# A change to a kernel

A Trainium2 kernel in raw Bass. Each change is traced through the code before it is run; then its result is given, and at the end why.

## The inputs

The reference program's inputs, by name, type and shape:

~~~text
x: float32 [4, 1024, 256]
ctx_1024: float32 [4, 154, 256]
g_xattn: float32 [1]
g_ffn: float32 [1]
L0_xattn_wq: float32 [16, 256, 16]
L0_xattn_bq: float32 [16, 16]
L0_xattn_wk: float32 [16, 256, 16]
L0_xattn_bk: float32 [16, 16]
L0_xattn_wv: float32 [16, 256, 16]
L0_xattn_bv: float32 [16, 16]
L0_xattn_wo: float32 [256, 256]
L0_xattn_bo: float32 [256]
L0_ffn_router_w: float32 [256, 16]
L0_ffn_expert_bias: float32 [16]
L0_ffn_shared_w1: float32 [1, 256, 1024]
L0_ffn_shared_w2: float32 [1, 256, 1024]
L0_ffn_shared_w3: float32 [1, 1024, 256]
L0_ffn_routed_w1: float32 [16, 256, 256]
L0_ffn_routed_w2: float32 [16, 256, 256]
L0_ffn_routed_w3: float32 [16, 256, 256]
~~~

## The kernel

This version passes the check below. Parts that the changes do not touch are left out, as marked.

~~~python
from contextlib import ExitStack
import concourse.bass as bass
from concourse import mybir
F32 = mybir.dt.float32
F32R = mybir.dt.float32r
I32 = mybir.dt.int32
U32 = mybir.dt.uint32
ALU = mybir.AluOpType
ACT = mybir.ActivationFunctionType
AX = mybir.AxisListType.X
P = 128
QUAD = 32
CHUNK_TILES = 4
CH = CHUNK_TILES * P
# ... lines 15 to 77 left out
    if kind in ("ST", "SA", "SE", "SF"):
        return "S"
    if kind in ("PV", "PV3", "VB"):
# ... lines 81 to 85 left out
    if kind in ("W0", "W1", "Q0", "Q1", "RT"):
        return "M"
    if kind in ("CT", "KB", "N0", "N1", "X0", "XX", "C0", "C1", "MT"):
        return "T"
    return None
def bank_table(chunks, ring):
    table, last, turn = {}, {}, 0
    for q in range(-2, chunks + 1):
        for kind, u in step_events(q, chunks, "PE"):
            bank = bank_of(q, kind)
# ... lines 96 to 103 left out
def flamingo_block(nc, x, ctx_in, g_xattn, g_ffn, wq, bq, wk, bk, wv, bv, wo, bo,
                   router_w, expert_bias, sw1, sw2, sw3, rw1, rw2, rw3, out):
    B, SQ, D = x.shape
    SK = ctx_in.shape[1]
    H, _, HD = wq.shape
    KC = D // P
# ... lines 110 to 114 left out
    T = B * SQ
    NT, NCH = T // P, T // CH
# ... lines 117 to 119 left out
    KW = 2 * KP + HALF
    HV = HD + 1
    SCALE = float(HD) ** -0.5
    E, _, RH = rw1.shape
    SH = sw1.shape[2]
    HT = SH // P
    assert SQ == 2 * CH and D == 2 * P and P < SK <= P + QUAD and HD == 16 and H == 16
    x_t = x.rearrange("b (c p t) d -> p (b c) t d", p=P, t=CHUNK_TILES)
# ... lines 128 to 136 left out
    def over(host, at, name, shape, dt=F32):
        return nc.alloc_sbuf_tensor_at(name, shape, dt, offset=place[host] + 4 * at)
    def sem(name):
        return keep.enter_context(nc.semaphore(name))
    TOPK = 2
    TILES = (TOPK * T - E) // P + E
    TILES += TILES % 2
# ... lines 144 to 150 stand in the diff
    def chunk_tiles(q):
        return bass.ds(q * CHUNK_TILES, CHUNK_TILES)
    dve_holds, pool_holds, sp_holds = sem("dve_holds"), sem("pool_holds"), sem("sp_holds")
    x_sb = sbuf("x_sb", [P, NT, D])
    x_chunks = x_sb[:].rearrange("p (c t) d -> p c t d", t=CHUNK_TILES)
    xn2_rows = nc.dram_tensor("xn2_rows", [P, NT, D], F32, kind="Internal").ap()
    xn2T_cols = nc.dram_tensor("xn2T_cols", [P, KC, T], F32, kind="Internal").ap()
    key_rows = nc.dram_tensor("key_rows", [2, PAIRS, QUAD, B, 2 * KP], F32, kind="Internal").ap()
    value_rows = nc.dram_tensor("value_rows", [B, SK - P, H, HD + 1], F32, kind="Internal").ap()
    query_rows = nc.dram_tensor("query_rows", [NCH, 2, PAIRS, QUAD, CH], F32, kind="Internal").ap()
    hot = sbuf("hot", [P, NT, TOPK, E])
    hots = sbuf("hots", [P, NT, E])
    gate = sbuf("gate", [P, NT, TOPK])
    shared_w_loaded = sem("shared_w_loaded")
    ident = sbuf("ident", [P, P])
# ... lines 166 to 170 left out
    with ExitStack() as st:
        def sb(name, shape, dt=F32):
            return sbuf(name, shape, dt, st)
        def ps(name, banks=1):
            return st.enter_context(nc.psum_tensor(name, [P, banks * CH], F32))
        q_st = [sb(f"q_st{i}", [ROWS + 2, PAIRS, CH], F32R) for i in range(2)]
        s12_hi = over("q_st0", 0, "s12_hi", [P, KC, 2, SH], F32R)
        s3_hi = over("q_st1", 0, "s3_hi", [P, HT, D], F32R)
        s12_lo = over("shared_w", 0, "s12_lo", [P, KC, 2, SH], F32R)
# ... lines 180 to 218 left out
        no_home = sb("no_home", [P, TILES, 2], I32)
# ... lines 220 to 229 left out
        def bank(q, kind, u=0):
# ... lines 231 to 283 left out
        def keys_of(p):
            first = p * KW
# ... lines 286 to 290 left out
        with nc.Block() as block:
            @block.sync
            def _(sp):
# ... lines 294 to 297 left out
                def load_x(first, last, done):
                    sp.dma_start(x_chunks[:, first:last], x_t[:, first:last]).then_inc(done, 16)
# ... lines 300 to 335 left out
                def load_remaining_values(b):
                    after(sp, pv_done, 8 * b)
                    sp.wait_ge(v_stored, 16 * (b + 1))
                    for j in range(4):
                        at = HALF * (j // 2) + 2 * (RP - REM) * (j // 2) + j % 2
                        first = 8 * (j // 2) + j % 2
                        sp.dma_start(v_rem[at:at + 2 * REM - 1:2, :, QUAD * j:QUAD * j + HV],
                                     value_rows[b, :, first:first + 7:2, :]).then_inc(v_loaded, 16)
# ... lines 344 to 355 left out
                def step(q):
                    n, e, r = q + 1, q + 2, q - 1
                    for kind, u in step_events(q, NCH, "SP"):
# ... lines 359 to 380 left out
                        if kind == "TO":
                            sp.wait_ge(xn2T_ready, 2 * q)
                            sp.dma_start(xn2T_cols[:, :, r * CH:(r + 1) * CH], xn2T[:]).then_inc(xn2T_stored, 16)
                        if kind == "ZS":
                            count = TILES // NCH // len(BACK["ZS"])
                            first = q * (TILES // NCH) + u * count
# ... lines 387 to 413 left out
            def _(pool):
                g = nc.gpsimd
                count = [0]
                def const(ins):
                    ins.then_inc(consts_done, 1)
                    count[0] += 1
                    pool.wait_ge(consts_done, count[0])
                def select(ap, pattern, base, mult):
                    const(g.affine_select(out=ap, in_=ap, compare_op=ALU.not_equal, fill=1.0, base=base,
                                          pattern=pattern, channel_multiplier=mult))
                const(g.memset(ident[:], 0.0))
                select(ident[:], [[-1, P]], 0, 1)
                assert count[0] == IDENT
                const(g.memset(minus_half[:], -0.5))
                const(g.memset(ones_rows[:], 0.0))
                select(ones_rows[:, 0:2 * KP].rearrange("r (n i) -> r n i", i=2), [[0, KP], [-1, 2]], 0, 1)
                for i in range(2):
# ... lines 431 to 437 stand in the diff
                const(g.memset(v_main[:, :, :, HD:HV], 1.0))
                const(g.memset(v_rest[:, :, HD:HV], 1.0))
                const(g.memset(v_rem[:], 0.0))
                assert count[0] == CONSTS
                def route_step(r, u):
                    t = chunk_tiles(r)
                    pool.wait_ge(route, r * ROUTE + u)
                    if u == 2:
                        last = g.tensor_tensor(sel[:], score[:], bias_sb[:].rearrange(
                            "p (o e) -> p o e", o=1).to_broadcast([P, 4, E]), ALU.add)
                    if u == 7:
                        last = g.tensor_tensor(hots[:, t, :], hot[:, t, 0, :], hot[:, t, 1, :], ALU.add)
                    if u == 8:
                        pool.wait_ge(homes_cleared, 16)
                        last = g.tensor_tensor(gated[:], hot[:, t], score[:].rearrange(
                            "p t (o e) -> p t o e", o=1).to_broadcast([P, 4, TOPK, E]), ALU.mult)
                    if u == 10:
                        last = g.tensor_tensor(gate[:, t, :], gate[:, t, :], tg[:, 1:2].rearrange(
                            "p (t k) -> p t k", t=1).to_broadcast([P, 4, TOPK]), ALU.mult)
                    last.then_inc(route, 1)
                def pad_keys(b):
                    pool.wait_ge(kf_ready, 3 * (b + 1))
                    g.tensor_copy(kf[:, 0, SK:KP], kf[:, 0, SK - 1:SK].to_broadcast([P, KP - SK])).then_inc(kf_padded, 1)
                    g.tensor_copy(kf[:, 1, 0:RP - REM], kf[:, 1, RP - REM:RP - REM + 1].to_broadcast([P, RP - REM])
                                  ).then_inc(kf_padded, 1)
                def step(q):
                    n, e, r = q + 1, q + 2, q - 1
                    for kind, u in step_events(q, NCH, "POOL"):
                        if kind == "P1":
# ... lines 467 to 470 left out
                            g.tensor_tensor(nb[:], nm[:], rstd[:], ALU.mult).then_inc(rstd_ready, 1)
                        if kind == "P2":
# ... lines 473 to 476 left out
                            g.tensor_tensor(nb2[:], nm2[:], rstd2[:], ALU.mult).then_inc(rstd2_ready, 1)
# ... lines 478 to 491 left out
            def _(act):
# ... lines 493 to 502 left out
                def keep_context(b):
                    act.wait_ge(ctxT_done, b + 1)
                    s.copy(ctxT[:, :, b, :], bank(min(b, 1) - 2, "CT", b)[:, 0:2 * SK].rearrange("p (c k) -> p c k", c=2)).then_inc(ctxT_ready, 1)
# ... lines 506 to 529 left out
                def step(q):
# ... lines 531 to 534 left out
                    for kind, u in step_events(q, NCH, "ACT"):
# ... lines 536 to 557 left out
                        if kind in ("Q0", "Q1"):
# ... lines 559 to 563 left out
                            s.activation(qh[:, c, :], bank(q, kind)[:], ACT.Identity, bias=bq_sb[:, c:c + 1]).then_inc(qh_ready, 1)
# ... lines 565 to 581 left out
                        if kind == "ST":
# ... lines 583 to 585 left out
                            s.activation(probs[:, g % 2, i, :], bank(q, "ST", u)[:], ACT.Exp, scale=SCALE).then_inc(probs_ready, 1)
# ... lines 587 to 606 left out
            def _(dve):
                v = nc.vector
                dve.wait_ge(consts_done, IDENT)
                v.reduce_sum(mask_sum[:], ident[:].rearrange("p (n d) -> p n d", d=HD), AX).then_inc(mask_step, 1)
                dve.wait_ge(mask_step, 1)
                v.reduce_sum(head_mask[:], mask_sum[:].rearrange("p (j i) -> p i j", i=2), AX).then_inc(mask_step, 1)
# ... lines 613 to 638 left out
                def moments(q, st_, mv_, ve_, nm_, step_sem, ve_read):
# ... lines 640 to 646 left out
                    v.tensor_scalar(ve_[:], mv_[:, :, 1], EPS, None, ALU.add).then_inc(step_sem, 1)
# ... lines 648 to 681 left out
                def divide(q, g):
# ... lines 683 to 688 left out
                    v.tensor_tensor(
# ... lines 690 to 692 left out
                        ALU.mult).then_inc(ctxn_ready, 1)
                def step(q):
                    n, e, r = q + 1, q + 2, q - 1
                    if q == 0:
                        dve.wait_ge(tg_ready, 1)
                        dve.wait_ge(rest_loaded, N_REST)
                        v.tensor_scalar(bo_sb[:], bo_sb[:], tg[:, 0:1], None, ALU.mult).then_inc(bo_ready, 1)
                    for kind, u in step_events(q, NCH, "DVE"):
# ... lines 701 to 708 left out
                        if kind in ("W0", "W1"):
# ... lines 710 to 714 left out
                            v.scalar_tensor_tensor(two, M[:].rearrange("p (t d) -> p t d", t=2), tg[:, 0:1],
                                                   two, ALU.mult, ALU.add).then_inc(att_ready, 1)
# ... lines 717 to 724 left out
                        if kind in ("Q0", "Q1"):
                            c = int(kind[1])
                            dve.wait_ge(qh_ready, 2 * e + c + 1)
                            v.scalar_tensor_tensor(ql[:, c, :], bank(q, kind)[:], bq_sb[:, c:c + 1], qh[:, c, :].bitcast(F32),
                                                   ALU.add, ALU.subtract).then_inc(ql_ready, 1)
                        if kind in ("SA", "SE", "SF"):
# ... lines 731 to 735 left out
                            v.reduce_max(mx[:, t, :, p], bank(q, kind, u)[:, 0:2 * SK].rearrange(
                                "p (k i) -> p i k", i=2), AX).then_inc(sa_read, 1)
# ... lines 738 to 754 left out
            def _(pe):
                mm, turn = nc.tensor.matmul, nc.tensor.transpose
# ... lines 757 to 837 left out
                def step(q):
                    n, e, r = q + 1, q + 2, q - 1
                    for kind, u in step_events(q, NCH, "PE"):
# ... lines 841 to 898 left out
                        if kind == "ST":
# ... lines 900 to 905 left out
                            if i < 4:
                                p = group_pairs(g)[i // 2]
                                first = keys_of(p)[0] + i % 2
                                last = mm(into, keys[:, first:first + 2 * P - 1:2], q_st[q % 3][:, p, :],
                                          start=True, stop=True)
                            else:
                                for p in group_pairs(g):
                                    first = keys_of(p)[1]
# ... lines 914 to 924 left out
                        if kind == "CT":
                            turn_context(u, bank(q, kind, u))
                        if kind == "KB":
                            project_keys(u, bank(q, kind, u))
# ... lines 929 to 932 left out
    with ExitStack() as st:
        def sb(name, shape, dt=F32):
            return sbuf(name, shape, dt, st)
        def ps(name):
            return st.enter_context(nc.psum_tensor(name, [P, CH], F32))
        TILE_TURNS = 6
        YS = 4
        MAX_TILES = T // P
        NR = RH // P
        x_rows = slots_x
        shared_hi = sb("shared_hi", [P, KC * 2 * SH + HT * D])
        assert place["shared_hi"] == place["q_st0"]
        act_all = sb("act_all", [P, 8, CH])
        w12 = sb("w12", [P, E, KC, 2 * RH])
        w3 = sb("w3", [P, E, NR, D])
        w12_lo = over("w12", 0, "w12_lo", [P, E, KC, 2 * RH], F32R)
        w12_hi = over("shared_w", 0, "w12_hi", [P, E, KC, 2 * RH], F32R)
        assert place["act_all"] + 4 * 8 * CH == place["shared_w"] + 4 * E * KC * 2 * RH
        expert_words = KC * 2 * RH
# ... lines 952 to 958 stand in the diff
                             for i in range(2)] for name, part, dt in (("xT", 0, F32), ("xT_hi", 1, F32R), ("xT_lo", 0, F32R)))
        act_s, act_hi, act_lo = ([over("act_all", (4 * part + i) * CH, f"{name}{i}", [P, CH], dt) for i in range(4)]
                                 for name, part, dt in (("act_s", 0, F32), ("act_hi", 1, F32R), ("act_lo", 0, F32R)))
        iota_p = sb("iota_p", [P, MAX_TILES])
        iota_t = sb("iota_t", [1, TILES])
        before = sb("before", [P, P])
        ones = sb("ones", [P, P])
        warm = sb("warm", [P, 2])
        home = sb("home", [P, NT], I32)
        N = NT * E
# ... lines 969 to 974 stand in the diff
        tmp, rank = (scratch[:, at + i * N:at + (i + 1) * N].rearrange("p (t e) -> p t e", e=E) for i in (3, 4))
        xs = [sb(f"xs{i}", [P, D]) for i in range(2)]
        hid = [sb(f"hid{i}", [P, D]) for i in range(2)]
        ys = [over("before", 0, "ys0", [P, D]), sb("ys1", [P, D])]
        ys += [over("x_sb", (i + 1) * D, f"ys{2 + i}", [P, D]) for i in range(YS - 2)]
        xsT_hi, xsT_lo = ([over("hot", (2 * part + i) * D, f"{name}{i}", [P, KC, P], F32R) for i in range(2)]
                          for part, name in enumerate(("xsT_hi", "xsT_lo")))
        hidT = [over("hots", i * D, f"hidT{i}", [P, NR, P]) for i in range(2)]
        assert TOPK * NT * E >= 4 * D and NT * E >= 2 * D and place["ones"] == place["before"] + 4 * P and D == 2 * P
        count_e, pad_e, end_e = sb("count_e", [P, E]), sb("pad_e", [P, E]), sb("end_e", [P, E])
        shift_e = sb("shift_e", [P, E])
        slot_f = sb("slot_f", [P, NT, TOPK])
# ... lines 987 to 993 stand in the diff
        tile_home = [sb(f"tile_home{i}", [P, 1], I32) for i in range(YS)]
        EARLY = 2 * CHUNK_TILES * D // (KC * 2 * RH)
# ... lines 996 to 1006 stand in the diff
        steps = sem("steps")
        ranks_done, ranks_kept = sem("ranks_done"), sem("ranks_kept")
        slots_ready = sem("slots_ready")
        tiles_ready = sem("tiles_ready")
# ... lines 1011 to 1016 left out
        homes_loaded, home_ready = sem("homes_loaded"), sem("home_ready")
        rows_placed = [sem(f"rows_placed{i}") for i in range(2)]
        xs_loaded = [sem(f"xs_loaded{i}") for i in range(2)]
        xsT_hi_ready = sem("xsT_hi_ready")
        xs_turned, xsT_ready = sem("xs_turned"), sem("xsT_ready")
        up_done, sil_ready, hid_ready = sem("up_done"), sem("sil_ready"), sem("hid_ready")
        hid_turned, hidT_ready = sem("hid_turned"), sem("hidT_ready")
# ... lines 1024 to 1031 stand in the diff
            with eng.Fori(0, turns) as j:
                for i in range(turn):
                    step(j * turn + first + i, (first + i) % 4)
            for t in range(first + turns * turn, last):
                step(t, t % 4)
# ... lines 1037 to 1042 left out
        with nc.Block() as block:
            @block.sync
            def _(sp):
                for i in range(2):
                    sp.dma_start(xT[i][:], xn2T_cols[:, :, i * CH:(i + 1) * CH]).then_inc(xT_loaded[i], 16)
                for i in range(2):
                    sp.dma_start(rows[i], xn2_rows[:, i * CHUNK_TILES:(i + 1) * CHUNK_TILES, :]
                                 ).then_inc(rows_loaded[i], 16)
                def load_w12(experts):
                    for kc in range(KC):
                        for u, w in enumerate((rw1, rw2)):
                            sp.dma_start(w12[:, experts, kc, u * RH:(u + 1) * RH],
                                         w[experts, kc * P:(kc + 1) * P, :].rearrange("e p n -> p e n")
                                         ).then_inc(w12_loaded, 16)
                def load_w3(experts):
                    for r in range(NR):
                        sp.dma_start(w3[:, experts, r, :],
                                     rw3[experts, r * P:(r + 1) * P, :].rearrange("e p n -> p e n")
# ... lines 1061 to 1071 stand in the diff
                        sp.wait_ge(h_done, HT * (c - 1))
                        sp.dma_start(xT[i][:], xn2T_cols[:, :, c * CH:(c + 1) * CH]).then_inc(xT_loaded[i], 16)
                        if c >= 3:
                            store_base(c - 3)
# ... lines 1076 to 1078 left out
                for c in range(NCH - 3, NCH - 1):
                    sp.wait_ge(h_done, HT * (c + 2))
                    store_base(c)
                for i in range(2):
# ... lines 1083 to 1089 stand in the diff
                load_w3(slice(LATE, E))
                store_base(NCH - 1)
# ... lines 1092 to 1109 stand in the diff
                count = [0]
                def const(ins):
                    ins.then_inc(iotas_done, 1)
                    count[0] += 1
                    pool.wait_ge(iotas_done, count[0])
                fl = dict(allow_small_or_imprecise_dtypes=True)
                const(g.iota(home[:].rearrange("p (c t) -> p c t", t=CHUNK_TILES),
                             pattern=[[CH, NCH], [1, CHUNK_TILES]], base=0, channel_multiplier=CHUNK_TILES))
                const(g.iota(iota_p[:], pattern=[[P, MAX_TILES]], base=0, channel_multiplier=0, **fl))
# ... lines 1119 to 1124 stand in the diff
                                      pattern=[[1, P]], channel_multiplier=-1))
                assert count[0] == IOTAS
                pool.wait_ge(slots_ready, 1)
                def place(c, i, j):
                    after(pool, rows_placed[i], j * N_SCATTER)
                    pool.sem_inc(pool_holds, 1)
                    g.tensor_copy(idx[i][:], slot[:, chunk_tiles(c), :]).then_inc(idx_ready, 1)
                    g.tensor_copy(home_now[i][:, :, :, 0], home[:, chunk_tiles(c)].rearrange(
                        "p (t o) -> p t o", o=1).to_broadcast([P, CHUNK_TILES, TOPK])).then_inc(idx_ready, 1)
# ... lines 1134 to 1136 left out
                    pool.sem_inc(pool_holds, 1)
                    for t in range(CHUNK_TILES):
                        for k in range(TOPK):
                            at_slot = bass.IndirectOffsetOnAxis(ap=idx[i][:, t, k:k + 1], axis=0)
                            pool.indirect_dma_start(out=x_rows, out_offset=at_slot, in_=rows[i][:, t, :],
                                                    in_offset=None).then_inc(rows_placed[i], 16)
                            pool.indirect_dma_start(out=slot_home, out_offset=at_slot, in_=home_now[i][:, t, k, :],
# ... lines 1144 to 1149 left out
                def store_tile(t, i):
                    first = isinstance(t, int) and t < YS + 2
                    if not first:
                        prior = pool.value_load(tile_wait[0:1, bass.ds(t, 1)], min_val=16, max_val=16 * (TILES // YS))
                    pool.wait_ge(home_ready, t + 1)
                    pool.wait_ge(ys_ready, t + 1)
                    if first and t >= 1:
                        pool.wait_ge(ys_stored[(t - 1) % YS], 16 * ((t - 1) // YS + 1))
                    if not first:
                        pool.wait_ge(ys_stored[(i - 2) % YS], (t - 2 - (i - 2) % YS) * (16 // YS) + 16)
                        pool.sem_inc(pool_holds, 1)
# ... lines 1161 to 1175 stand in the diff
                run_tiles(pool, YS + 2, TILES, store_tile, 2 * YS)
            @block.scalar
            def _(act):
                s = nc.scalar
# ... lines 1180 to 1183 left out
                def keep_ranks():
                    act.wait_ge(ranks_done, 1)
                    s.copy(rank[:], bank[4][:].rearrange("p (t e) -> p t e", e=E)).then_inc(ranks_kept, 1)
                    s.copy(total[:], bank[5][:].rearrange("p (t e) -> p e t", e=E)).then_inc(ranks_kept, 1)
                def shared(c, i):
                    for m in range(HT):
                        n = c * HT + m
                        if m == 0 and isinstance(c, int) and c == 0:
# ... lines 1192 to 1194 left out
                        after(act, act_used, n - 3)
                        s.activation(act_s[m % 4][:], bank[m % 2][:], ACT.Silu).then_inc(silu_ready, 1)
                        act.wait_ge(prod_ready, n + 1)
                        s.copy(act_hi[m % 4][:], act_s[m % 4][:]).then_inc(act_hi_ready, 1)
                        if m == 3 and not (isinstance(c, int) and c == NCH - 1):
                            high_xT(c + 1, 1 - i)
                run_chunks(act, shared)
                act.wait_ge(w12_loaded, 16 * 4 * KC)
                act.wait_ge(h_done, NCH * HT)
                for n, e in enumerate(split_order):
# ... lines 1205 to 1216 stand in the diff
                    act.wait_ge(up_done, t + 1)
                    after(act, hid_turned, t - 1)
                    s.activation(hid[i][:], bank[2 + i][:, 0:RH], ACT.Silu).then_inc(sil_ready, 1)
                turn_in(0, 0)
# ... lines 1221 to 1229 left out
                run_tiles(act, 4, TILES, tile_step)
                silu(TILES - 1, 1)
            @block.vector
            def _(dve):
                v = nc.vector
                done = [0]
                def then(ins):
                    done[0] += 1
                    ins.then_inc(steps, 1)
                    dve.wait_ge(steps, done[0])
                def over_e(ap):
                    return ap.rearrange("p (o e) -> p o e", o=1).to_broadcast([P, NT, E])
                def count_tokens():
                    then(v.tensor_tensor_scan(upto[:].rearrange("p e t -> p (e t)"), total[:].rearrange("p e t -> p (e t)"),
                                              zero_row, 0.0, ALU.add, ALU.add))
                    then(v.tensor_copy(end_e[:], upto[:, :, NT - 1]))
                    then(v.tensor_copy(count_e[:, 0:1], end_e[:, 0:1]))
                    then(v.tensor_tensor(count_e[:, 1:E], end_e[:, 1:E], end_e[:, 0:E - 1], ALU.subtract))
                def count_tiles():
                    cmp = tmp[:].rearrange("p t e -> p (t e)").rearrange("p (e n) -> p e n", e=E)
                    then(v.tensor_tensor(cmp, count_e[:].rearrange("p (e o) -> p e o", o=1).to_broadcast([P, E, MAX_TILES]),
                                         iota_p[:].rearrange("p (o n) -> p o n", o=1).to_broadcast([P, E, MAX_TILES]),
                                         ALU.is_gt))
                    then(v.reduce_sum(pad_e[:], cmp, AX))
                    then(v.tensor_tensor(shift_e[:], count_e[:], end_e[:], ALU.subtract))
                    then(v.tensor_tensor_scan(end_e[:], pad_e[:], zero_row[:, 0:E], 0.0, ALU.add, ALU.add))
                    then(v.tensor_tensor(pad_e[:], end_e[:], pad_e[:], ALU.subtract))
                    then(v.scalar_tensor_tensor(shift_e[:], pad_e[:], float(P), shift_e[:], ALU.mult, ALU.add))
                def place_tokens():
                    then(v.tensor_tensor(upto[:], upto[:], total[:], ALU.subtract))
                    then(v.tensor_tensor(tmp[:], rank[:], upto[:].rearrange("p e t -> p t e"), ALU.add))
                    then(v.tensor_tensor(tmp[:], tmp[:], over_e(shift_e[:]), ALU.add))
                def pick_slots():
                    for k in range(TOPK):
                        then(v.tensor_tensor(total[:].rearrange("p e t -> p (e t)").rearrange("p (t e) -> p t e", e=E),
                                             hot[:, :, k, :], tmp[:], ALU.mult))
                        then(v.reduce_sum(slot_f[:, :, k], total[:].rearrange("p e t -> p (e t)").rearrange(
                            "p (t e) -> p t e", e=E), AX))
                    v.tensor_copy(slot[:], slot_f[:]).then_inc(slots_ready, 1)
                def tiles_experts():
                    then(v.tensor_tensor(tile_cmp[:], end_e[0:1, :].rearrange("p (o e) -> p o e", o=1).to_broadcast(
                        [1, TILES, E]), iota_t[:].rearrange("p (t o) -> p t o", o=1).to_broadcast([1, TILES, E]), ALU.is_le))
# ... lines 1272 to 1283 stand in the diff
                    v.tensor_tensor(xT_lo[i][:], xT[i][:], xT_hi[i][:].bitcast(F32), ALU.subtract).then_inc(xT_ready, 1)
                def shared(c, i):
                    first = isinstance(c, int) and c == 0
                    for m in range(HT):
                        n = c * HT + m
                        if first:
# ... lines 1290 to 1292 left out
                        v.tensor_tensor(act_s[m % 4][:], act_s[m % 4][:], bank[2 + m % 2][:], ALU.mult
                                        ).then_inc(prod_ready, 1)
                        dve.wait_ge(act_hi_ready, n + 1)
                        v.tensor_tensor(act_lo[m % 4][:], act_s[m % 4][:], act_hi[m % 4][:].bitcast(F32), ALU.subtract
                                        ).then_inc(act_ready, 1)
                        if m == 3 and not (isinstance(c, int) and c == NCH - 1):
# ... lines 1299 to 1304 stand in the diff
                                count_tokens()
                            elif m == 1:
                                count_tiles()
                            elif m == 2:
                                place_tokens()
                            elif m == 4:
# ... lines 1311 to 1316 stand in the diff
                        row = x_sb[:, bass.ds(c * CHUNK_TILES + t, 1), :].rearrange("p o d -> p (o d)")
                        last = v.scalar_tensor_tensor(row, bank[4 + t][:, 0:D], tg[:, 1:2], row, ALU.mult, ALU.add)
                    last.then_inc(y_added, 1)
                run_chunks(dve, shared)
# ... lines 1321 to 1330 stand in the diff
                                    xsT_hi[i][:].bitcast(F32), ALU.subtract).then_inc(xsT_ready, 1)
                def hidden(t, i):
                    dve.wait_ge(sil_ready, t + 1)
                    v.tensor_tensor(hid[i][:], hid[i][:], bank[2 + i][:, RH:2 * RH], ALU.mult).then_inc(hid_ready, 1)
                def turn_hidden(t, i):
                    dve.wait_ge(hid_turned, t + 1)
                    after(dve, down_done, t - 1)
                    v.tensor_copy(hidT[i][:], bank[4 + i][:, 0:RH].rearrange("p (c k) -> p c k", c=NR)
                                  ).then_inc(hidT_ready, 1)
# ... lines 1340 to 1350 stand in the diff
                low_xs(1, 1)
                hidden(0, 0)
# ... lines 1353 to 1358 stand in the diff
                outputs(0, 0)
                low_xs(4, 0)
                hidden(3, 1)
                turn_hidden(2, 0)
                outputs(1, 1)
                def tile_step(t, k):
                    i = k % 2
                    if not isinstance(t, int) or t + 3 < TILES:
# ... lines 1367 to 1370 left out
                for t in range(2, YS):
                    tile_step(t, t)
                run_tiles(dve, YS, TILES - 2, tile_step, 2 * YS)
                turn_hidden(TILES - 1, 1)
                outputs(TILES - 2, YS - 2)
                outputs(TILES - 1, YS - 1)
            @block.tensor
            def _(pe):
                mm, turn = nc.tensor.matmul, nc.tensor.transpose
                pe.wait_ge(iotas_done, IOTAS)
                mm(bank[4][:], before[:], hots[:].rearrange("p t e -> p (t e)"), start=True, stop=True)
                mm(bank[5][:], ones[:], hots[:].rearrange("p t e -> p (t e)"), start=True, stop=True
                   ).then_inc(ranks_done, 1)
                def three_passes(out_, lhs_hi, lhs_lo, rhs_hi, rhs_lo, start, stop):
                    mm(out_, lhs_hi, rhs_hi, start=start, stop=False)
                    mm(out_, lhs_hi, rhs_lo, start=False, stop=False)
                    return mm(out_, lhs_lo, rhs_hi, start=False, stop=stop)
                def shared(c, i):
                    first = isinstance(c, int) and c == 0
                    pe.wait_ge(xT_ready, c + 1)
                    for m in range(HT):
                        n = c * HT + m
                        after(pe, prod_ready, n - 1)
                        cols = slice(m * P, (m + 1) * P)
                        for u in range(2):
                            for kc in range(KC):
                                last = three_passes(bank[2 * u + m % 2][:], s12_hi[:, kc, u, cols],
# ... lines 1398 to 1402 left out
                        elif not first:
                            down_shared(c - 1, HT - 2 + m)
                def down_shared(c, m):
                    pe.wait_ge(act_ready, c * HT + m + 1)
                    if isinstance(c, int) and c == 0:
# ... lines 1408 to 1411 left out
                    for t in range(CHUNK_TILES):
                        rows_ = slice(t * P, (t + 1) * P)
                        last = three_passes(bank[4 + t][:, 0:D], act_hi[m % 4][:, rows_], act_lo[m % 4][:, rows_],
                                            s3_hi[:, m, :], s3_lo[:, m, :], m == 0, m == HT - 1)
                    last.then_inc(act_used, 1)
# ... lines 1417 to 1423 stand in the diff
                    pe.wait_ge(xs_loaded[i], (t - i) * 8 + 16)
                    after(pe, xsT_ready, t - 1)
                    for kc in range(KC):
                        last = turn(bank[i][:, kc * P:(kc + 1) * P], xs[i][:, kc * P:(kc + 1) * P], ident[:])
                    last.then_inc(xs_turned, 1)
                def up(t, i, e):
                    pe.wait_ge(xsT_ready, t + 1)
                    after(pe, hid_ready, t - 1)
                    for kc in range(KC):
                        hi, lo = (w[:, bass.ds(e, 1), kc, :].rearrange("p o n -> p (o n)") for w in (w12_hi, w12_lo))
                        last = three_passes(bank[2 + i][:], xsT_hi[i][:, kc, :], xsT_lo[i][:, kc, :], hi, lo,
                                            kc == 0, kc == KC - 1)
                    last.then_inc(up_done, 1)
                def turn_hidden(t, i):
                    pe.wait_ge(hid_ready, t + 1)
                    after(pe, hidT_ready, t - 1)
                    for r in range(NR):
                        last = turn(bank[4 + i][:, r * P:(r + 1) * P], hid[i][:, r * P:(r + 1) * P], ident[:])
                    last.then_inc(hid_turned, 1)
                def down(t, i, e):
                    pe.wait_ge(hidT_ready, t + 1)
                    after(pe, ys_ready, t - 1)
                    for r in range(NR):
                        last = mm(bank[6 + i][:, 0:D], hidT[i][:, r, :],
                                  w3[:, bass.ds(e, 1), r, :].rearrange("p o n -> p (o n)"),
# ... lines 1449 to 1461 stand in the diff
                        kept.clear()
                    kept[u + 2] = expert(t + 2)
                    turn_in(t + 3, 1 - i)
                    up(t + 2, i, kept[u + 2])
# ... lines 1466 to 1507 left out
~~~

## The check

Each version is built for the chip and then run in the instruction-level simulator with its race detector on. The run must end, and the outputs must be finite and agree with the reference within bounds. A version can fail by a data race, a semaphore race, a deadlock, NaN or inf, wrong values, a read of memory that it has not written, or a refusal by the build. The simulator fills memory that was never written with NaN and refuses most reads of bytes that still belong to an earlier tile.

## Change 1, to the kernel above

~~~diff
--- before.py
+++ after.py
@@ -144,7 +144,6 @@
     assert TILES % NCH == 0
     slots_x = nc.dram_tensor("slots_x", [TILES * P, D], F32, kind="Internal").ap()
     slot_home = nc.dram_tensor("slot_home", [TILES * P, 2], I32, kind="Internal").ap()
-    sums = nc.dram_tensor("sums", [T + TILES * P, D], F32, kind="Internal").ap()
     def after(eng, semaphore, value):
         if not isinstance(value, int) or value > 0:
             eng.wait_ge(semaphore, value)
@@ -431,7 +430,7 @@
                     const(g.memset(raw(k_st[i][:]).rearrange("r (p n) -> r p n", n=KW)[:, :, 2 * KP:KW], 0.0))
                 const(g.memset(zeros[:], 0.0))
                 const(g.memset(no_home[:].bitcast(F32), 0.0))
-                const(g.iota(no_home[:, :, 0], pattern=[[1, TILES]], base=T, channel_multiplier=TILES))
+                const(g.iota(no_home[:, :, 0], pattern=[[0, TILES]], base=T, channel_multiplier=0))
                 const(g.iota(iota_e[:], pattern=[[1, E]], base=0, channel_multiplier=0,
                              allow_small_or_imprecise_dtypes=True))
                 const(g.memset(v_main[:], 0.0))
@@ -952,7 +951,6 @@
         up_only = [e for e in range(E) if e * expert_words < KC * 2 * SH
                    or 0 <= e * expert_words - (KC * 2 * SH + HT * D) < KC * 2 * SH]
         split_order = up_only + [e for e in range(E) if e not in up_only]
-        POOL_SPLITS = (1, 4, 7, 10, 13)
         LATE = E - 4 * KC * CH // (NR * D)
         assert 2 * LATE >= E
         xT, xT_hi, xT_lo = ([over("w3", LATE * NR * D + (2 * part + i) * KC * CH, f"{name}{i}", [P, KC, CH], dt)
@@ -969,6 +967,7 @@
         scratch = w3[:, 0:LATE].rearrange("p e r d -> p (e r d)")
         assert TILES * E + 5 * N <= LATE * NR * D
         tile_cmp = scratch[0:1, 0:TILES * E].rearrange("p (t e) -> p t e", e=E)
+        inner = scratch[0:1, 0:TILES]
         at = TILES * E
         total, upto = (scratch[:, at + i * N:at + (i + 1) * N].rearrange("p (e t) -> p e t", e=E) for i in range(2))
         zero_row = scratch[:, at + 2 * N:at + 3 * N]
@@ -987,7 +986,17 @@
         slot = sb("slot", [P, NT, TOPK], I32)
         tile_f, tile_e = sb("tile_f", [1, TILES]), sb("tile_e", [1, TILES], I32)
         landed, same = over("hid0", 0, "landed", [1, TILES + YS]), over("hid1", 0, "same", [1, TILES])
-        tile_wait, all_landed = sb("tile_wait", [1, TILES], I32), sb("all_landed", [1, YS], I32)
+        tile_wait = sb("tile_wait", [1, TILES], I32)
+        span, tile_nr = (over("hid0", 96 + i * TILES, n, [E + 1, TILES]) for i, n in enumerate(("span", "tile_nr")))
+        free_all = over("hid1", 96, "free_all", [E + 1, P])
+        left_at = over("hid1", 96 + P, "left_at", [P, E])
+        first, last_ = (sb(n, [P, E + 1]) for n in ("first", "last_"))
+        from_, to = (sb(n, [E + 1, 1]) for n in ("from_", "to"))
+        row_of, nr_p = sb("row_of", [P, 2 * E + 1]), sb("nr_p", [P, E])
+        place_nr = sb("place_nr", [P, P])
+        left = over("x_sb", 2 * CHUNK_TILES * D, "left", [P, E, P])
+        spare = over("slot_f", 0, "spare", [P, TILES])
+        home_f, home_at = over("x_sb", 3 * D, "home_f", [P, TILES]), over("x_sb", 3 * D + TILES, "home_at", [P, TILES], I32)
         idx = [sb(f"idx{i}", [P, CHUNK_TILES, TOPK], I32) for i in range(2)]
         home_now = [sb(f"home_now{i}", [P, CHUNK_TILES, TOPK, 2], I32) for i in range(2)]
         homes = over("x_sb", 0, "homes", [P, TILES, 2], I32)
@@ -996,11 +1005,11 @@
         rows = [w12[:, 0:EARLY].rearrange("p e c n -> p (e c n)").rearrange("p (i t d) -> p i t d", i=2, d=D)[:, i]
                 for i in range(2)]
         gates_in = homes[:].bitcast(F32)
-        sums_t = sums[0:T, :].rearrange("(c p t) d -> p c t d", p=P, t=CHUNK_TILES)
         out_rows = out.rearrange("b q d -> (b q) d")
+        out_t = out_rows.rearrange("(c p t) d -> p c t d", p=P, t=CHUNK_TILES)
         bank = [ps(f"bank{i}") for i in range(8)]
         w12_loaded, w12_hi_ready = sem("w12_loaded"), sem("w12_hi_ready")
-        w12_ready, w12_ready_pool = sem("w12_ready"), sem("w12_ready_pool")
+        w12_ready = sem("w12_ready")
         we_loaded = sem("we_loaded")
         iotas_done = sem("iotas_done")
         xT_loaded = [sem(f"xT_loaded{i}") for i in range(2)]
@@ -1024,8 +1033,9 @@
         down_done, ys_ready = sem("down_done"), sem("ys_ready")
         ys_stored = [sem(f"ys_stored{i}") for i in range(YS)]
         base_stored = sem("base_stored")
-        out_stored = sem("out_stored")
-        IOTAS = 7
+        left_marked, free_turned, free_found = sem("left_marked"), sem("free_turned"), sem("free_found")
+        spread, spread_kept = sem("spread"), sem("spread_kept")
+        IOTAS = 12
         N_SCATTER = 2 * 16 * CHUNK_TILES * TOPK
         def run_tiles(eng, first, last, step, turn=TILE_TURNS):
             turns = (last - first) // turn
@@ -1061,11 +1071,11 @@
                                      ).then_inc(we_loaded, 16)
                 load_w12(slice(EARLY, E))
                 sp.wait_ge(slots_ready, 1)
-                sp.wait_ge(tiles_ready, 2)
+                sp.wait_ge(tiles_ready, 1)
                 load_w3(slice(0, LATE))
                 def store_base(c):
                     sp.wait_ge(y_added, c + 1)
-                    sp.dma_start(sums_t[:, c], x_chunks[:, c]).then_inc(base_stored, 16)
+                    sp.dma_start(out_t[:, c], x_chunks[:, c]).then_inc(base_stored, 16)
                 for j in range(1, NCH // 2):
                     for i in range(2):
                         c = j * 2 + i
@@ -1083,7 +1093,8 @@
                     sp.wait_ge(rows_placed[i], NCH // 2 * N_SCATTER)
                 load_w12(slice(0, EARLY))
                 def load_tile(t, i):
-                    sp.dma_start(xs[i][:], x_rows[bass.ds(t * P, P), :]).then_inc(xs_loaded[i], 16)
+                    after(sp, xs_turned, t - 1)
+                    sp.dma_start(xs[i % 2][:], x_rows[bass.ds(t * P, P), :]).then_inc(xs_loaded[i % 2], 16)
                 load_tile(0, 0)
                 load_tile(1, 1)
                 sp.wait_ge(h_done, NCH * HT)
@@ -1092,18 +1103,9 @@
                 sp.wait_ge(base_stored, 16 * NCH)
                 sp.dma_start(homes[:], slot_home.rearrange("(t p) o -> p t o", p=P), allow_slow_non_contiguous=True
                              ).then_inc(homes_loaded, 16)
-                counts = [sp.value_load(all_landed[0:1, i:i + 1], min_val=16 * (TOPK * T // P // YS),
-                                        max_val=16 * (TILES // YS)) for i in range(YS)]
-                for i in range(YS):
-                    sp.wait_ge(ys_stored[i], counts[i])
-                    sp.sem_inc(sp_holds, 1)
-                for c in range(NCH):
-                    rows_ = slice(c * CH, (c + 1) * CH)
-                    sp.dma_start(out_rows[rows_, :].rearrange("(p t) d -> p t d", p=P),
-                                 sums[rows_, :].rearrange("(p t) d -> p t d", p=P)).then_inc(out_stored, 16)
+                run_tiles(sp, 2, TILES, load_tile)
                 for i in range(YS):
                     sp.wait_ge(ys_stored[i], 16 * (TILES // YS))
-                sp.wait_ge(out_stored, 16 * NCH)
             @block.gpsimd
             def _(pool):
                 g = nc.gpsimd
@@ -1119,6 +1121,11 @@
                 const(g.iota(iota_t[:], pattern=[[1, TILES]], base=0, channel_multiplier=0, **fl))
                 const(g.iota(landed[:].rearrange("p (n i) -> p n i", i=YS), pattern=[[16, TILES // YS + 1], [0, YS]],
                              base=0, channel_multiplier=0, **fl))
+                const(g.iota(tile_nr[:], pattern=[[1, TILES]], base=0, channel_multiplier=0, **fl))
+                const(g.iota(nr_p[:], pattern=[[0, E]], base=0, channel_multiplier=1, **fl))
+                const(g.iota(place_nr[:], pattern=[[1, P]], base=0, channel_multiplier=0, **fl))
+                const(g.memset(row_of[:], 0.0))
+                const(g.iota(row_of[:, E:E + 1], pattern=[[0, 1]], base=0, channel_multiplier=CHUNK_TILES, **fl))
                 const(g.memset(ones[:], 1.0))
                 const(g.memset(zero_row[:], 0.0))
                 const(g.affine_select(out=before[:], in_=ones[:], compare_op=ALU.is_gt, fill=0.0, base=0,
@@ -1161,15 +1168,9 @@
                         pool.wait_ge(ys_stored[(i - 1) % YS], prior)
                     pool.sem_inc(pool_holds, 1)
                     pool.indirect_dma_start(
-                        out=sums, out_offset=bass.IndirectOffsetOnAxis(ap=tile_home[i][:], axis=0),
+                        out=out_rows, out_offset=bass.IndirectOffsetOnAxis(ap=tile_home[i][:], axis=0),
                         in_=ys[i][:], in_offset=None, compute_op=ALU.add).then_inc(ys_stored[i], 16)
-                for n in POOL_SPLITS:
-                    e = split_order[n]
-                    pool.wait_ge(w12_hi_ready, n + 1)
-                    g.tensor_tensor(w12_lo[:, e], w12[:, e], w12_hi[:, e].bitcast(F32), ALU.subtract
-                                    ).then_inc(w12_ready_pool, 1)
-                pool.wait_ge(tiles_ready, 2)
-                pool.wait_ge(homes_loaded, 16)
+                pool.wait_ge(tiles_ready, 1)
                 pool.wait_ge(base_stored, 16 * NCH)
                 for t in range(YS + 2):
                     store_tile(t, t % YS)
@@ -1205,12 +1206,8 @@
                     if n == len(up_only):
                         act.wait_ge(act_used, NCH * HT)
                     s.copy(w12_hi[:, e], w12[:, e]).then_inc(w12_hi_ready, 1)
-                def load_tile(t, i):
-                    act.dma_start(xs[i][:], x_rows[bass.ds(t * P, P), :]).then_inc(xs_loaded[i], 16)
                 def turn_in(t, i):
                     act.wait_ge(xs_turned, t + 1)
-                    if not isinstance(t, int) or t + 2 < TILES:
-                        load_tile(t + 2, i)
                     after(act, up_done, t - 1)
                     s.copy(xsT_hi[i][:], bank[i][:, 0:D].rearrange("p (c k) -> p c k", c=KC)).then_inc(xsT_hi_ready, 1)
                 def silu(t, i):
@@ -1272,12 +1269,44 @@
                     then(v.reduce_sum(tile_f[:], tile_cmp[:], AX))
                     then(v.tensor_scalar(tile_e[:], tile_f[:], float(E - 1), None, ALU.min))
                     then(v.tensor_tensor(same[:, 1:TILES], tile_f[:, 1:TILES], tile_f[:, 0:TILES - 1], ALU.is_equal))
-                    v.scalar_tensor_tensor(tile_wait[:, 1:TILES], same[:, 1:TILES], -16.0, landed[:, YS:YS + TILES - 1],
-                                           ALU.mult, ALU.add).then_inc(tiles_ready, 1)
+                    then(v.memset(inner[:, TILES - 1:TILES], 0.0))
+                    then(v.tensor_tensor(inner[:, 1:TILES - 1], same[:, 1:TILES - 1], same[:, 2:TILES], ALU.mult))
+                    then(v.scalar_tensor_tensor(tile_wait[:, 1:TILES], inner[:, 1:TILES], -16.0, landed[:, YS:YS + TILES - 1],
+                                                ALU.mult, ALU.add))
+                    then(v.tensor_copy(first[:, 0:E], pad_e[:]))
+                    then(v.tensor_copy(first[:, E:E + 1], end_e[:, E - 1:E]))
+                    then(v.memset(last_[:], float(TILES)))
+                    then(v.tensor_copy(last_[:, 0:E], end_e[:]))
+                    for column, ends in ((from_, first), (to, last_)):
+                        then(v.tensor_tensor(ends[0:E + 1, :], ends[0:E + 1, :], ident[0:E + 1, 0:E + 1], ALU.mult))
+                        then(v.reduce_sum(column[:], ends[0:E + 1, :], AX))
+                    then(v.tensor_scalar(span[:], tile_nr[:], from_[:], None, ALU.is_ge))
+                    then(v.scalar_tensor_tensor(span[:], tile_nr[:], to[:], span[:], ALU.is_lt, ALU.mult))
+                def count_left():
+                    then(v.tensor_tensor(shift_e[:], end_e[:], pad_e[:], ALU.subtract))
+                    then(v.scalar_tensor_tensor(shift_e[:], shift_e[:], -float(P), count_e[:], ALU.mult, ALU.add))
+                    then(v.scalar_tensor_tensor(left_at[:], hots[:, 0, :], 8.0 * P, rank[:, 0, :], ALU.mult, ALU.subtract))
+                    then(v.scalar_tensor_tensor(left_at[:], count_e[:], float(P), left_at[:], ALU.is_lt, ALU.mult))
+                    then(v.scalar_tensor_tensor(left_at[:], left_at[:], float(P), shift_e[:], ALU.add, ALU.add))
+                    v.tensor_tensor(left_at[:], left_at[:], nr_p[:], ALU.add).then_inc(tiles_ready, 1)
+                def mark_left():
                     dve.wait_ge(tiles_ready, 1)
-                    then(v.tensor_scalar(same[:], iota_t[:], end_e[0:1, E - 1:E], None, ALU.is_lt))
-                    then(v.reduce_sum(tile_f[:, 0:YS], same[:].rearrange("p (n i) -> p i n", i=YS), AX))
-                    v.tensor_scalar(all_landed[:], tile_f[:, 0:YS], 16.0, None, ALU.mult).then_inc(tiles_ready, 1)
+                    dve.wait_ge(base_stored, 16 * (NCH - 2))
+                    v.tensor_tensor(left[:], place_nr[:].rearrange("p (o n) -> p o n", o=1).to_broadcast([P, E, P]),
+                                    left_at[:].rearrange("p (e o) -> p e o", o=1).to_broadcast([P, E, P]), ALU.is_equal
+                                    ).then_inc(left_marked, 1)
+                def keep_free():
+                    dve.wait_ge(free_turned, 1)
+                    v.tensor_copy(free_all[:], bank[5][0:E + 1, 0:P]).then_inc(free_found, 1)
+                def keep_spare():
+                    dve.wait_ge(spread, 1)
+                    v.tensor_scalar(spare[:], bank[4][:, 0:TILES], float(-T), None, ALU.add).then_inc(spread_kept, 1)
+                def find_homes():
+                    dve.wait_ge(homes_loaded, 16)
+                    dve.wait_ge(spread_kept, 1)
+                    then(v.tensor_copy(home_f[:], homes[:, :, 0]))
+                    then(v.scalar_tensor_tensor(spare[:], home_f[:], float(T), spare[:], ALU.is_ge, ALU.mult))
+                    then(v.tensor_tensor(home_at[:], home_f[:], spare[:], ALU.add))
                 dve.wait_ge(iotas_done, IOTAS)
                 def low_xT(c, i):
                     dve.wait_ge(xT_hi_ready, c + 1)
@@ -1299,6 +1328,8 @@
                             low_xT(c + 1, 1 - i)
                         if m == 1 and not first:
                             add_outputs(c - 1)
+                        if m == 3 and isinstance(c, int) and c == NCH - 1:
+                            mark_left()
                         if first:
                             if m == 0:
                                 dve.wait_ge(ranks_kept, 2)
@@ -1311,6 +1342,7 @@
                                 pick_slots()
                             elif m == 5:
                                 tiles_experts()
+                                count_left()
                 def add_outputs(c):
                     dve.wait_ge(act_used, c * HT + HT)
                     for t in range(CHUNK_TILES):
@@ -1321,10 +1353,13 @@
                 for n, e in enumerate(split_order):
                     if n == 2:
                         add_outputs(NCH - 1)
-                    if n not in POOL_SPLITS:
-                        dve.wait_ge(w12_hi_ready, n + 1)
-                        v.tensor_tensor(w12_lo[:, e], w12[:, e], w12_hi[:, e].bitcast(F32), ALU.subtract
-                                        ).then_inc(w12_ready, 1)
+                    if n == 4:
+                        keep_free()
+                    if n == 6:
+                        keep_spare()
+                    dve.wait_ge(w12_hi_ready, n + 1)
+                    v.tensor_tensor(w12_lo[:, e], w12[:, e], w12_hi[:, e].bitcast(F32), ALU.subtract
+                                    ).then_inc(w12_ready, 1)
                 def low_xs(t, i):
                     dve.wait_ge(xsT_hi_ready, t + 1)
                     v.tensor_tensor(xsT_lo[i][:], bank[i][:, 0:D].rearrange("p (c k) -> p c k", c=KC),
@@ -1340,11 +1375,10 @@
                 def outputs(t, i):
                     dve.wait_ge(down_done, t + 1)
                     if isinstance(t, int) and t < YS:
-                        if t == 0:
-                            dve.wait_ge(homes_loaded, 16)
+                        pass
                     else:
                         dve.wait_ge(ys_stored[i], (t - i) * (16 // YS))
-                    v.tensor_copy(tile_home[i][:], homes[:, bass.ds(t, 1), 0]).then_inc(home_ready, 1)
+                    v.tensor_copy(tile_home[i][:], home_at[:, bass.ds(t, 1)]).then_inc(home_ready, 1)
                     v.tensor_scalar(ys[i][:], bank[6 + i % 2][:, 0:D], gates_in[:, bass.ds(t, 1), 1], None, ALU.mult
                                     ).then_inc(ys_ready, 1)
                 low_xs(0, 0)
@@ -1353,6 +1387,7 @@
                 low_xs(2, 0)
                 hidden(1, 1)
                 turn_hidden(0, 0)
+                find_homes()
                 low_xs(3, 1)
                 hidden(2, 0)
                 turn_hidden(1, 1)
@@ -1417,7 +1452,7 @@
                 run_chunks(pe, shared)
                 down_shared(NCH - 1, HT - 2)
                 down_shared(NCH - 1, HT - 1)
-                pe.wait_ge(tiles_ready, 2)
+                pe.wait_ge(tiles_ready, 1)
                 def expert(t):
                     return pe.value_load(tile_e[0:1, bass.ds(t, 1)], min_val=0, max_val=E - 1)
                 def turn_in(t, i):
@@ -1449,13 +1484,20 @@
                                   start=r == 0, stop=r == NR - 1)
                     last.then_inc(down_done, 1)
                 pe.wait_ge(y_added, NCH)
+                pe.wait_ge(left_marked, 1)
+                for e in range(E + 1):
+                    last = mm(bank[5][0:E + 1, 0:P], row_of[:, E - e:2 * E + 1 - e], left[:, e, :] if e < E else ident[:],
+                              start=e == 0, stop=e == E)
+                last.then_inc(free_turned, 1)
                 turn_in(0, 0)
                 turn_in(1, 1)
-                pe.wait_ge(w12_ready, E - len(POOL_SPLITS))
-                pe.wait_ge(w12_ready_pool, len(POOL_SPLITS))
+                pe.wait_ge(free_found, 1)
+                mm(bank[4][:, 0:TILES], free_all[:], span[:], start=True, stop=True).then_inc(spread, 1)
+                pe.wait_ge(w12_ready, E)
                 up(0, 0, expert(0))
                 turn_in(2, 0)
                 up(1, 1, expert(1))
+                pe.wait_ge(spread_kept, 1)
                 turn_hidden(0, 0)
                 def tile_step(t, i, u=0):
                     if u == 0:
~~~

### Trace

1. Hunks in order.
 - `sums` (DRAM) removed. `no_home` homes become the constant T.
 - `POOL_SPLITS` removed. `inner` added over scratch.
 - `all_landed` removed. New overlays: `span`, `tile_nr` (hid0); `free_all`, `left_at` (hid1); `left`, `home_f`, `home_at` (x_sb); `spare` (slot_f).
 - New allocations: `first`, `last_`, `from_`, `to`, `row_of`, `nr_p`, `place_nr`.
 - `out_t` replaces `sums_t`. Semaphores added and removed; IOTAS 7 to 12.
 - SP: base rows go to `out`, tile loads move here, the final copy goes. Pool: five new constants, scatter-add into `out_rows`, splits removed. ACT: `load_tile` removed.
 - DVE: `inner`, span, `count_left`, `mark_left`, `keep_free`, `keep_spare`, `find_homes`, all splits.
 - PE: 17 matmuls into bank 5, one into bank 4, new waits.

2. Shapes. SQ = 1024 and D = 256. `mm(bank[4][:], before[:], hots...)` needs NT*E = 512, and the splits index 13, so E = 16, NT = 32, T = 4096, NCH = 8. `up` fills a 512-column bank, so 2*RH = 512, RH = 256, NR = 2. TILES = 63 + 16 = 79, made 80. SH = 1024 fits `h_done` and HT = 8.

3. Overlay extents. hid0 has 256 words: landed 0..84, span 96..176, tile_nr 176..256. hid1: same 0..80, free_all 96..224, left_at 224..240. x_sb chunk 0: homes 0..160, ys2/ys3 256..768, home_f 768..848, home_at 848..928. `left` takes words 2048..4096, which are chunks 2 and 3. `spare` has 80 words over a slot_f of 64, so it spills over the first 16 words of `slot`, chunks 0 and 1.

4. Does Pool still read that part of `slot`? `keep_spare` stands at n == 6, after DVE waited `w12_hi_ready`. ACT makes that only after `act.wait_ge(w12_loaded, 16 * 4 * KC)`, and the last w12 load follows SP's full wait on `rows_placed`. All placing is over; closed.

5. Are the base stores of chunks 2 and 3 done before `left`? `mark_left` waits `base_stored` for 96. `store_base(6)` needs h_done 64, and PE's last m needs prod_ready 62, which DVE gives only after `mark_left`. So exactly six DMAs can have counted, and 96 means all of chunks 0..5. `store_base(5)` needs h_done 56, reachable earlier. No deadlock and no mixed count.

6. Constants: 7 + tile_nr, nr_p, place_nr, memset row_of, iota row_of = 12, equal to IOTAS. `row_of[:, E - e:2 * E + 1 - e]` is 17 wide with 4p in column e. PSUM row e holds the free token row of each place; row 16 holds 4n.

7. Are the free places right? For count < 128: left_at = p - rank + count, with 1024 added for a member, so non-members fill the places from count on. For larger counts with a partial tile: p + remainder, using tile-0 tokens, which do not lie in the expert's last tile. An exact multiple leaves no place. `spare` is row - T, home T + (row - T) = row. Values agree, and the padding gate is 0.

8. PSUM. Bank 5 is written after `y_added` NCH and read by `keep_free`; PE waits `free_found` before later use. Bank 4 is read by `keep_spare`, and PE waits `spread_kept` before `turn_hidden(0, 0)`. hid0 and hid1 are rewritten by ACT only after `up_done`; matmuls complete in program order, so the reads of span and free_all are over. Closed.

9. SP loads: load t waits xs_turned t - 1, so tile t - 2 has left `xs[i % 2]`. Loads 0 and 1 precede the homes load, and load 2 precedes any need by PE's third turn. `find_homes` waits homes_loaded, issued before the tile loop. No cycle.

10. Scatter-adds. `tile_wait[t]` is 16*((t+3)//4) - 16*inner, and a wait for tile t - 2 is always made. A last tile of an expert and its successor have inner 0 and wait for t - 1. After the last expert, tile_f is 16 for every tile, so inner is 1 from the second trailing tile to tile 78. All of these add to rows 4p. Tile t can then be in flight with tile t - 1 on the same DRAM rows. Formerly the homes were unique. The Trainium skill's DMA page says nothing holds the bytes between an accumulate's read and write. Both adders are zero, so the values survive, but the two accesses are unordered whenever there are three or more trailing tiles. This is a possible data race, dependent on the routed counts and on what the detector sees of indirect addresses.

11. Space, in bytes per partition for the second stage. x_sb 32768, hot 4096, hots 2048, gate 256, ident 512: 39680. The assert on act_all fixes shared_w through act_all at 4*16384 = 65536. w12 65536, w3 32768. Sum 203520.

12. The small ones, in words: iota_p 32, iota_t 80, before 128, ones 128, warm 2, home 32, xs 512, hid 512, ys1 256, four of [P, E] 64, slot_f 64, slot 64, tile_f 80, tile_e 80, tile_wait 80, tile_home 4, idx 16, home_now 32. That is 2166 words, 8664 bytes. Before the change all_landed adds 16: 212200 in all, plus `tg` and whatever lines 166 to 170 hold.

13. The Trainium skill's SBUF page gives 224 KiB active less 16 KiB of scratch, about 208 KiB, 212992 bytes. The earlier kernel fits with at most 792 bytes left. New allocations: first 17, last_ 17, from_ 1, to 1, row_of 33, nr_p 16, place_nr 128 = 213 words, 852 bytes. The total is 203520 + 8664 + 852 = 213036, at least 44 bytes over, and `tg` adds more. No printed allocation besides all_landed was given back. Rows with fewer partitions still reserve all 128.

14. Weighing. The space fault would come first, at the build, on every schedule, if the limit is exactly 208 KiB; the excess is small and the page gives the figure as approximate. Behind it stands the unordered zero-add of trailing tiles. Everything else traced closes. The forecast is a build refusal for lack of SBUF space, with moderate confidence.

Verdict before the run: the build refuses it (chance of passing: 40 in 100).

### Result

The version was refused by the build.

~~~text
AssertionError: ran out of SBUF while allocating tensor place_nr (dt.float32[128, 128]); need 512B, have 288B (base=229056, top=229344)
  line 1548, in kernel: flamingo_block(nc, *args)
  line 996, in flamingo_block: place_nr = sb("place_nr", [P, P])
  line 934, in sb: return sbuf(name, shape, dt, st)
  line 131, in sbuf: tensor = stack.enter_context(nc.sbuf_tensor(name, shape, dt))
~~~

## Trying a fix

Steps 11 to 13 found the shortage. The refused `place_nr` needs 512B against 288B, already behind `first`, `last_`, `from_`, `to`, `row_of` and `nr_p`. All seven are dead before `outputs(1, 1)` first writes `ys1`, whose 256 words can host them. Step 10's trailing-tile overlap is mended too.

~~~diff
--- before.py
+++ after.py
@@ -991,8 +991,8 @@
         free_all = over("hid1", 96, "free_all", [E + 1, P])
         left_at = over("hid1", 96 + P, "left_at", [P, E])
-        first, last_ = (sb(n, [P, E + 1]) for n in ("first", "last_"))
-        from_, to = (sb(n, [E + 1, 1]) for n in ("from_", "to"))
-        row_of, nr_p = sb("row_of", [P, 2 * E + 1]), sb("nr_p", [P, E])
-        place_nr = sb("place_nr", [P, P])
+        place_nr = over("ys1", 0, "place_nr", [P, P])
+        row_of, nr_p = over("ys1", P, "row_of", [P, 2 * E + 1]), over("ys1", P + 40, "nr_p", [P, E])
+        first, last_ = (over("ys1", P + 56 + i * (E + 1), n, [P, E + 1]) for i, n in enumerate(("first", "last_")))
+        from_, to = (over("ys1", P + 90 + i, n, [E + 1, 1]) for i, n in enumerate(("from_", "to")))
         left = over("x_sb", 2 * CHUNK_TILES * D, "left", [P, E, P])
         spare = over("slot_f", 0, "spare", [P, TILES])
@@ -1272,4 +1272,6 @@
                     then(v.memset(inner[:, TILES - 1:TILES], 0.0))
                     then(v.tensor_tensor(inner[:, 1:TILES - 1], same[:, 1:TILES - 1], same[:, 2:TILES], ALU.mult))
+                    then(v.scalar_tensor_tensor(inner[:, 1:TILES - 1], tile_f[:, 1:TILES - 1], float(E),
+                                                inner[:, 1:TILES - 1], ALU.is_lt, ALU.mult))
                     then(v.scalar_tensor_tensor(tile_wait[:, 1:TILES], inner[:, 1:TILES], -16.0, landed[:, YS:YS + TILES - 1],
                                                 ALU.mult, ALU.add))
~~~

The overlays end at word 220 of `ys1`'s 256, so the change allocates no more than the passing kernel did. The last reader, the `row_of` matmuls, precedes `free_turned`, and DVE waits for it before writing `ys1`. Trailing tiles have `tile_f` equal to `E`; the new product clears `inner`, so each scatter-add waits for the one before. The remaining risk is a race or lifetime complaint in the many other new overlays, which the build had hidden. Chance of passing: 77 in 100.

The patched version was refused by the build.

~~~text
AssertionError: SBUF tensor last__4737 offset=226628 not aligned to 32
  line 1550, in kernel: flamingo_block(nc, *args)
  line 995, in flamingo_block: first, last_ = (over("ys1", P + 56 + i * (E + 1), n, [P, E + 1]) for i, n in enumerate(("first", "last_")))
  line 995, in <genexpr>: first, last_ = (over("ys1", P + 56 + i * (E + 1), n, [P, E + 1]) for i, n in enumerate(("first", "last_")))
  line 138, in over: return nc.alloc_sbuf_tensor_at(name, shape, dt, offset=place[host] + 4 * at)
~~~

### A second try, on top of the first

The first fault is gone: the message names `last_`, built after `place_nr`, `row_of`, `nr_p` and `first`. The patch fell short in its offsets. The build wants an overlay to start at a multiple of 32 bytes, which is 8 words. Offset 226628 is `ys1` plus 4 * (128 + 56 + 17) = 804 bytes, so `ys1` starts at 225824, a multiple of 32, and the 17-word step to `last_` leaves a remainder of 4. Words 0, 128, 168 and 184 are multiples of 8 and were accepted. The same slip stands in `from_` at word 218 and `to` at 219. A repair that keeps these overlays in `ys1` has to supply word offsets divisible by 8 within its 256 words. The other new overlays start at words 0, 96, 176, 224, 768, 848 and 2048, all divisible by 8.

~~~diff
--- before.py
+++ after.py
@@ -993,6 +993,6 @@
         place_nr = over("ys1", 0, "place_nr", [P, P])
         row_of, nr_p = over("ys1", P, "row_of", [P, 2 * E + 1]), over("ys1", P + 40, "nr_p", [P, E])
-        first, last_ = (over("ys1", P + 56 + i * (E + 1), n, [P, E + 1]) for i, n in enumerate(("first", "last_")))
-        from_, to = (over("ys1", P + 90 + i, n, [E + 1, 1]) for i, n in enumerate(("from_", "to")))
+        first, last_ = (over("ys1", P + 56 + 24 * i, n, [P, E + 1]) for i, n in enumerate(("first", "last_")))
+        from_, to = (over("ys1", P + 104 + 8 * i, n, [E + 1, 1]) for i, n in enumerate(("from_", "to")))
         left = over("x_sb", 2 * CHUNK_TILES * D, "left", [P, E, P])
         spare = over("slot_f", 0, "spare", [P, TILES])
~~~

The pieces now start at words 0, 128, 168, 184, 208, 232 and 240; the longest reach of each stays below the next start, and `to` ends at 241 of 256. No space is added, so the tail of small tiles still fits. The readers of these words all precede the first write of `ys1`. What remains is a fault in the change's other new waits or overlays, none of which has yet run; the trace and recount close them. Chance of passing: 80 in 100.

The patched version passed the check.

The run confirms that the aligned overlays in `ys1` fit and that the whole version passes; it was not run on a chip. The patch cures the build fault, allocates nothing new in place of the seven tensors, and loses no part of the change. The added product on `inner` gives up the overlap of neighbouring trailing scatter-adds. No run tested that hunk alone, so whether the check would have objected without it is not proven.

## Why change 1 failed

The sum of all live allocations, rounding included, must not pass the top that the builder allows. The Trainium skill's SBUF page puts active memory at 224 KiB per partition, about 208 KiB of it usable. The builder reserves each tensor's bytes on all 128 partitions. The change added seven tensors, `first`, `last_`, `from_`, `to`, `row_of`, `nr_p` and `place_nr`, and gave back only `all_landed` for them.

On a chip. The build refuses this version, so no program exists and nothing reaches a chip.

The trace in hindsight. The forecast was right, for the right cause. Step 13 decided it, on the sums of steps 11 and 12. Its "at least 44 bytes over" is a lower bound: the build stopped with 224 bytes missing at `place_nr`, with `idx`, `home_now` and `tile_home` still to come.

Those 44 bytes leave out `tg`, which stands in left-out lines and only adds to them, but they rest on the approximate limit. The result confirms the shortage, but the message gives a top address and not where allocation starts, so it does not by itself confirm the approximate 208 KiB.

The second concern, step 10's overlapping zero-adds of trailing tiles, was never run by itself. The patched version orders those adds and passes, which does not show that the check would have refused them unordered.

To carry over. When a change adds small resident tensors to a kernel near the SBUF limit, sum every allocation per partition in bytes, net of what is given back, and treat each sum as a lower bound because of rounding and unseen tensors.
